# A change to a kernel

A Trainium2 kernel in raw Bass. Each change is traced through the code before it is run; then its result is given, and at the end why.

## The inputs

From the reference program:

~~~python
kernel_name = 'mk_flamingo_gated_d4_seqx_r8_c29ca9'
~~~

The reference program's inputs, by name, type and shape:

~~~text
x: float32 [16, 56, 256]
ctx_512: float32 [16, 1500, 64]
g_xattn: float32 [4]
g_ffn: float32 [4]
L0_xattn_Wq: float32 [256, 256]
L0_xattn_Wkv_expand: float32 [512, 64]
L0_xattn_Wout: float32 [256, 256]
L0_ffn_Wg: float32 [16, 256]
L0_ffn_W1: float32 [16, 176, 256]
L0_ffn_W2: float32 [16, 256, 176]
L0_ffn_W3: float32 [16, 176, 256]
L0_ffn_W1s: float32 [352, 256]
L0_ffn_W2s: float32 [256, 352]
L0_ffn_W3s: float32 [352, 256]
L1_xattn_Wq: float32 [2048, 256]
L1_xattn_w_kc_q: float32 [16, 128, 192]
L1_xattn_w_kc_kv: float32 [16, 128, 64]
L1_xattn_W_qr: float32 [16, 192, 64]
L1_xattn_W_kr: float32 [16, 64, 64]
L1_xattn_Wo: float32 [256, 2048]
L1_ffn_weight: float8_e4m3fn [256, 256]
L1_ffn_weight_scale: float32 []
L1_ffn_input_scale: bfloat16 []
L2_xattn_Wq: float32 [2048, 256]
L2_xattn_w_kc_q: float32 [16, 128, 192]
L2_xattn_w_kc_kv: float32 [16, 128, 64]
L2_xattn_W_qr: float32 [16, 192, 64]
L2_xattn_W_kr: float32 [16, 64, 64]
L2_xattn_Wo: float32 [256, 2048]
L2_ffn_router_w: float32 [256, 8]
L2_ffn_gate_w: float32 [8, 256, 512]
L2_ffn_up_w: float32 [8, 256, 512]
L2_ffn_down_w: float32 [8, 512, 256]
L3_xattn_Wq: float32 [2048, 256]
L3_xattn_w_kc_q: float32 [16, 128, 192]
L3_xattn_w_kc_kv: float32 [16, 128, 64]
L3_xattn_W_qr: float32 [16, 192, 64]
L3_xattn_W_kr: float32 [16, 64, 64]
L3_xattn_Wo: float32 [256, 2048]
L3_ffn_router_w: float32 [16, 256]
L3_ffn_expert_bias: float32 [16]
L3_ffn_gate_proj: float32 [16, 256, 224]
L3_ffn_up_proj: float32 [16, 256, 224]
L3_ffn_down_proj: float32 [16, 224, 256]
~~~

## The kernel

This version passes the check below. Parts that the changes do not touch are left out, as marked.

~~~python
from contextlib import ExitStack
import numpy as np
import concourse.bass as bass
from concourse import mybir
FP32 = mybir.dt.float32
F32R = mybir.dt.float32r
BF16 = mybir.dt.bfloat16
U8 = mybir.dt.uint8
I32 = mybir.dt.int32
ALU = mybir.AluOpType
ACT = mybir.ActivationFunctionType
AX = mybir.AxisListType
B, S, H, L, D = 16, 56, 256, 1500, 64
NH, K, CQ = 16, 128, 192
T = B * S
NT = T // 128
KC = H // 128
HALF = T // 2
NP = NH // 2
KP = 125
NC = L // KP
SB = 500
NS = L // SB
CG = NC // NS
# ... lines 25 to 35 stand in the diff
        self.eng, self.sem, self.n = eng, sem, 0
    def mark(self, ins):
        self.n += 1
        ins.then_inc(self.sem, 1)
    def link(self, ins):
        self.mark(ins)
        self.eng.wait_ge(self.sem, self.n)
# ... lines 43 to 55 left out
        for sem in self.sets[1 - self.turn][:self.used[1 - self.turn]]:
# ... lines 57 to 66 left out
    def sb(self, name, shape, dt=FP32):
        return self.stack.enter_context(self.nc.sbuf_tensor(f"{self.name}_{name}", shape, dt))
    def sem(self, name):
        if not self.started:
            self.started = True
            self.semaphores.start()
        return self.semaphores.take()
# ... lines 74 to 77 left out
def load_inputs(nc, G):
    with Stage(nc, "load") as st:
        loaded, k0_done, tanh_done = st.sem("loaded"), st.sem("k0_done"), st.sem("tanh_done")
        k0 = st.sb("k0", [128, T])
        with nc.Block() as block:
            @block.sync
            def _(sp):
                Stage.semaphores.clear_earlier(sp)
                for dst, src in ((G["x"][:, :, :], G["x_in"]), (G["ident"][:, :], G["ident_in"]),
                                 (G["v0"][:, :, :], G["ctx0N"]), (k0[0:64, :], G["ctx0T"]), (k0[64:128, :], G["ctx0T"]),
                                 (G["gate"][:, 0:4], G["g_xattn"].broadcast_to([128, 4])),
                                 (G["gate"][:, 4:8], G["g_ffn"].broadcast_to([128, 4]))):
# ... lines 90 to 95 left out
            def _(dve):
# ... lines 97 to 99 left out
                dve.tensor_tensor(G["k0"][:, 1, :], k0[:, :], G["k0"][:, 0, :].bitcast(FP32),
                                  ALU.subtract).then_inc(k0_done, 1)
class Rotation:
    def __init__(self, G, st):
        self.G = G
        self.cosT, self.sinT = st.sb("cosT", [128, L]), st.sb("sinT", [128, L])
        self.cosN, self.sinN = st.sb("cosN", [KP, NC * D]), st.sb("sinN", [KP, NC * D])
# ... lines 107 to 135 stand in the diff
        sp.dma_start(self.G["kvt_lo"][rows, :], self.lo[:, u, :].bitcast(FP32)).then_inc(self.out_t[u], 16)
    def wait_stored(self, sp):
        for u in range(2):
            sp.wait_ge(self.out_t[u], B // 4 * 32)
            sp.wait_ge(self.out_n[u], B // 4 * 16)
    def sines(self, pool, i, m, u):
        pool.wait_ge(self.in_n[u], i * 16 + 16)
        pool.tensor_tensor(self.cm[:, u], self.cn[:, u], self.sinN[:, :].unsqueeze(1).broadcast_to([KP, 2, NC * D]),
                           ALU.mult).then_inc(self.sin_n, 1)
        pool.wait_ge(self.in_t[u], i * 32 + 32)
        pool.tensor_tensor(self.cs[:, u, :], self.cs[:, u, :], self.sinT[:, :], ALU.mult).then_inc(self.sin_t, 1)
    def cosines(self, dve, i, m, u):
        dve.wait_ge(self.in_t[u], i * 32 + 32)
        dve.tensor_tensor(self.ct[:, u, :], self.ct[:, u, :], self.cosT[:, :], ALU.mult).then_inc(self.cos_t, 1)
# ... lines 150 to 178 stand in the diff
        if l == 0:
            shapes = {"wq": [HD, NH, H], "wk": [HD, NH, D], "wv": [HD, NH, D], "wo": [HD, NH, H]}
        else:
            shapes = {"wqr": [D, NH, CQ], "wkr": [D, NH, D], "wc": [K, NH, CQ] if l == 2 else [CQH, 2, NH, K],
                      "wq": [K, NH, H], "wv": [K, NH, D], "wo": [K, NH, H]}
        self.tiles = {n: st.sb(n, shape) for n, shape in shapes.items()}
        self.sources = {n: G[f"L{l}_{n}"] for n in shapes}
    def __getitem__(self, n):
        return self.tiles[n]
    def load(self, sp, loaded):
        for n, tile in self.tiles.items():
            sp.dma_start(tile[:], self.sources[n]).then_inc(loaded, 16)
    def wait(self, sp, loaded):
        sp.wait_ge(loaded, 16 * len(self.tiles))
def normalise(nc, G, name, W=None):
    x, xT, PS, ident = G["x"], G["xT"], G["PS"], G["ident"]
    with Stage(nc, name) as st:
# ... lines 196 to 201 left out
        with nc.Block() as block:
# ... lines 203 to 209 left out
            def _(dve):
# ... lines 211 to 217 left out
                dve.tensor_scalar(ve[:, :], mv[:, :, 1], EPS, None, ALU.add).then_inc(var_ready, 1)
# ... lines 219 to 224 left out
                for i in range(NT):
                    dve.tensor_scalar(xn[:, i, :], x[:, i, :], mv[:, i, 0:1], r[:, i:i + 1],
                                      ALU.subtract, ALU.mult).then_inc(xn_ready, 1)
# ... lines 228 to 244 left out
    PS = G["PS"]
# ... lines 246 to 280 left out
def fold_latent(nc, G, l, W, A, Bm, Q=None, N=None):
    PS = G["PS"]
# ... lines 283 to 371 left out
def queries(nc, G, l, A, q_all):
    PS, xT = G["PS"], G["xT"]
    with Stage(nc, f"q{l}") as st:
        q_ready, hi_done, lo_done = (st.sem(n) for n in ("q_ready", "hi_done", "lo_done"))
# ... lines 376 to 403 left out
def split_queries(block, PS, q_all, groups, q_ready, hi_done, lo_done):
# ... lines 405 to 409 left out
    def _(act):
        for n, (p, e) in enumerate(groups):
            act.wait_ge(q_ready, n + 1)
            for odd in range(2):
                src, hi, _ = places(n, p, e, odd)
                act.activation(hi, src, ACT.Copy).then_inc(hi_done, 1)
    @block.vector
    def _(dve):
        for n, (p, e) in enumerate(groups):
            dve.wait_ge(hi_done, 2 * n + 2)
            for odd in range(2):
                src, hi, lo = places(n, p, e, odd)
                dve.tensor_tensor(lo, src, hi.bitcast(FP32), ALU.subtract).then_inc(lo_done, 1)
def rotated_queries(nc, G, Q, N, q_all):
    PS, xT = G["PS"], G["xT"]
    with Stage(nc, "q2") as st:
# ... lines 426 to 429 left out
        tables, big_ready, mul_done, rot_done, q_ready, hi_done, lo_done = (
# ... lines 431 to 433 left out
        with nc.Block() as block:
# ... lines 435 to 476 left out
            def _(act):
                act.activation(xs[:, 0], xT[:, :, :], ACT.Copy).then_inc(x_high, 1)
                for g in range(len(units) // 2):
                    act.wait_ge(q_ready, 2 * g + 2)
                    for odd in range(2):
                        src, hi, _ = places(g, odd)
                        act.activation(hi, src, ACT.Copy).then_inc(hi_done, 1)
            @block.vector
            def _(dve):
                def lows(g):
                    dve.wait_ge(hi_done, 2 * g + 2)
                    for odd in range(2):
                        src, hi, lo = places(g, odd)
# ... lines 490 to 512 left out
def attend_short(nc, G, q_all, ctxT):
    PS, ident, k0, v0 = G["PS"], G["ident"], G["k0"], G["v0"]
    SCALE = float(H // NH) ** -0.5
    W0 = 4 * 128
    with Stage(nc, "att0") as st:
# ... lines 518 to 521 left out
        mx, rs = st.sb("mx", [128, 2, NT]), st.sb("rs", [128, 2, NT])
# ... lines 523 to 526 left out
        mask_in, s_ready, masked, maxed, centred, exp_done, summed, inverted = (
            st.sem(n) for n in ("mask_in", "s_ready", "masked", "maxed", "centred", "exp_done", "summed", "inverted"))
        q_in = [st.sem(f"q_in{s}") for s in range(2)]
        t_ready, t_copied, o_ready, o_scaled, c_ready, c_copied, placed = (
            st.sem(n) for n in ("t_ready", "t_copied", "o_ready", "o_scaled", "c_ready", "c_copied", "placed"))
        rot = Rotation(G, st)
# ... lines 533 to 537 left out
        with nc.Block() as block:
# ... lines 539 to 558 left out
            def _(pe):
                def scores(m, first):
                    for s in range(2):
                        pe.wait_ge(q_in[s], m * 16 + 16)
                        if not first:
                            pe.wait_ge(masked, 2 * m + s - 1)
                        for t in range(NT):
                            for part in range(2):
                                last = pe.matmul(PS[s][:, t * S:t * S + S], qst[:, s, 128 * t:128 * t + 128],
                                                 k0[:, part, bass.ds((2 * m + s) * S, S)],
                                                 start=part == 0, stop=part == 1)
                        last.then_inc(s_ready, 1)
# ... lines 571 to 606 left out
            def _(dve):
                dve.wait_ge(mask_in, 16)
                dve.wait_ge(rot.tables, 64)
                def step(i, m, u, first, fresh):
                    for s in range(2):
                        n = 2 * m + s + 1
                        dve.wait_ge(s_ready, n)
                        dve.tensor_tensor(p[s], PS[s][:, 0:NT * S].rearrange("p (t k) -> p t k", t=NT),
                                          mask[:, :, :], ALU.add).then_inc(masked, 1)
                        dve.wait_ge(masked, n)
                        dve.tensor_reduce(mx[:, s, :], p[s], AX.X, ALU.max).then_inc(maxed, 1)
                        dve.wait_ge(maxed, n)
                        dve.tensor_tensor(p[s], p[s], mx[:, s, :].unsqueeze(2).broadcast_to([128, NT, S]),
                                          ALU.subtract).then_inc(centred, 1)
                    rot.cosines(dve, i, m, u)
                    if not first:
                        rot.lows(dve, m - 1, 1 - u)
                    for s in range(2):
                        n = 2 * m + s + 1
                        dve.wait_ge(exp_done, n)
                        dve.tensor_reduce(rs[:, s, :], p[s], AX.X, ALU.add).then_inc(summed, 1)
                        dve.wait_ge(summed, n)
                        dve.reciprocal(rs[:, s, :], rs[:, s, :]).then_inc(inverted, 1)
                    for s in range(2):
                        n = 2 * m + s + 1
                        dve.wait_ge(inverted, n)
                        dve.wait_ge(o_ready, n)
# ... lines 634 to 640 stand in the diff
            def _(act):
                def step(i, m, u, first, fresh):
                    for s in range(2):
                        act.wait_ge(centred, 2 * m + s + 1)
                        act.activation(p[s], p[s], ACT.Exp, scale=SCALE).then_inc(exp_done, 1)
                    for s in range(2):
                        for g, (a, z) in enumerate(((0, W0), (W0, T))):
                            act.wait_ge(t_ready, 2 * (2 * m + s) + g + 1)
                            act.activation(pT[:, s, a:z], PS[2 + g][0:S, 0:z - a], ACT.Copy).then_inc(t_copied, 1)
                    for s in range(2):
                        if not first:
                            act.wait_ge(placed, 4 * m)
                        act.wait_ge(c_ready, 2 * m + s + 1)
                        for odd in range(2):
                            copy_context(act, PS[6 + s], cT[:, s], odd, c_copied)
                    rot.highs(act, i, m, u, fresh)
                pairs(act, step)
            @block.gpsimd
# ... lines 659 to 665 stand in the diff
                        pool.wait_ge(c_copied, 2 * (2 * m + s) + 2)
                        for odd in range(2):
                            place_context(pool, ctxT, cT[:, s], (2 * m + s) * S, odd, placed)
                            pool.wait_ge(placed, 2 * (2 * m + s) + odd + 1)
                def step(i, m, u, first, fresh):
                    rot.sines(pool, i, m, u)
                    if not first:
                        pool.wait_ge(rot.sin_t, m + 1)
                        place(m - 1)
                pairs(pool, step)
                pool.wait_ge(rot.sin_t, B // 2)
                place(B // 2 - 1)
def copy_context(act, bank, cT, odd, c_copied):
    n = (NT + 1 - odd) // 2
    tiles = cT.rearrange("p h s -> p (h s)").rearrange("p (t r) -> p t r", r=128)
    act.activation(tiles[:, odd:NT:2, :], bank[64 * odd:64 * odd + D, 0:128 * n].rearrange("p (t r) -> p t r", r=128),
                   ACT.Copy).then_inc(c_copied, 1)
def place_context(pool, ctxT, cT, at, odd, placed):
    pool.tensor_copy(ctxT[64 * odd:64 * odd + 64, :, bass.ds(at, S)],
                     cT.rearrange("p (h two) s -> p two h s", two=2)[:, odd]).then_inc(placed, 1)
# ... lines 686 to 762 stand in the diff
                    e, j = u // 6, u % 6
                    if not (known(b, 1) and u < 2):
# ... lines 765 to 907 stand in the diff
        o_ready, x_done = st.sem("o_ready"), st.sem("x_done")
        with nc.Block() as block:
            @block.sync
            def _(sp):
                Stage.semaphores.clear_earlier(sp)
            @block.tensor
            def _(pe):
                for t in range(NT):
                    for h in range(NP):
                        last = pe.matmul(PS[t][:, 0:H], ctxT[:, h, 128 * t:128 * t + 128], Bm[:, h, :],
# ... lines 918 to 920 left out
            def _(dve):
                for t in range(NT):
                    dve.wait_ge(o_ready, t + 1)
                    dve.scalar_tensor_tensor(x[:, t, :], PS[t][:, 0:H], G["tanh"][:, l:l + 1], x[:, t, :],
                                             ALU.mult, ALU.add).then_inc(x_done, 1)
def route(nc, G, l, E, top, kind, rows, groups_per_expert):
    PS, xT, ident = G["PS"], G["xT"], G["ident"]
    with Stage(nc, f"route{l}") as st:
# ... lines 929 to 933 left out
        comb, combT = st.sb("comb", [128, NT, rows]), st.sb("combT", [rows, T])
        in_w, lg_ready, to_exp, exp_done, chain, comb_ready, tr_ready, tr_copied, stored = (
            st.sem(n) for n in ("in_w", "lg_ready", "to_exp", "exp_done", "chain", "comb_ready", "tr_ready",
# ... lines 937 to 940 left out
        with nc.Block() as block:
            @block.sync
            def _(sp):
# ... lines 944 to 947 left out
                sp.dma_start(G["comb"][0:rows * groups_per_expert, :].rearrange("(e g) n -> e g n", e=rows),
                             combT[:, :].unsqueeze(1).broadcast_to([rows, groups_per_expert, T])).then_inc(stored, 16)
# ... lines 950 to 965 left out
            def _(act):
                act.wait_ge(to_exp, 1)
                act.activation(e[:, :, :], (lg if kind == "sigmoid" else e)[:, :, :], ACT.Exp,
                               scale=-1.0 if kind == "sigmoid" else 1.0).then_inc(exp_done, 1)
# ... lines 970 to 973 left out
            def _(dve):
# ... lines 975 to 1015 left out
                over = e if kind == "softmax" else key
# ... lines 1017 to 1020 left out
def experts(nc, G, l, chunks, group_rows, W):
    PS, xT, x, ident = G["PS"], G["xT"], G["x"], G["ident"]
    GU = 2 * KC * 128
    groups = 128 // group_rows
    with Stage(nc, f"moe{l}") as st:
        raw = st.sb("raw", [128, 2, GU + H])
# ... lines 1027 to 1188 left out
def quantised_linear(nc, G, W):
    PS, xT, x = G["PS"], G["xT"], G["x"]
    with Stage(nc, "fp8") as st:
# ... lines 1192 to 1194 left out
        rs, sw = st.sb("rs", [128, 1]), st.sb("sw", [128, 1])
# ... lines 1196 to 1198 left out
        with nc.Block() as block:
# ... lines 1200 to 1208 left out
            def _(dve):
# ... lines 1210 to 1221 left out
                dve.tensor_tensor(q[:, :, :], y[:, :, :], step[:, :, :], ALU.subtract).then_inc(q_ready, 1)
# ... lines 1223 to 1230 left out
                dve.tensor_tensor(wb[:, :, :], wv[:, :, :], w2[:, :, :], ALU.mult).then_inc(w_ready, 1)
                for t in range(NT):
                    dve.wait_ge(o_ready, t + 1)
                    dve.scalar_tensor_tensor(x[:, t, :], PS[t][:, 0:H], sw[:, :], x[:, t, :],
                                             ALU.mult, ALU.add).then_inc(x_done, 1)
# ... lines 1236 to 1244 left out
class Banks:
    def __init__(self, tensor):
        self.all = tensor[:, :]
    def __getitem__(self, i):
        return self.all[:, 512 * i:512 * i + 512]
MOE = {
# ... lines 1251 to 1253 left out
}
CHUNKS = {0: 25, 2: 32, 3: 28}
def program(nc, G, out):
    with ExitStack() as stack:
        def sb(name, shape, dt=FP32):
            return stack.enter_context(nc.sbuf_tensor(name, shape, dt))
# ... lines 1260 to 1266 stand in the diff
        G["ident"], G["gate"], G["tanh"] = sb("ident", [128, 128]), sb("gate", [128, 8]), sb("tanh", [128, 8])
        G["PS"] = Banks(stack.enter_context(nc.psum_tensor("banks", [128, 8 * 512], FP32)))
        Stage.semaphores = Semaphores(nc, stack)
        for l in range(4):
            attention(nc, G, l)
        feed_forward(nc, G, 3, None)
# ... lines 1273 to 1280 left out
def feed_forward(nc, G, l, W):
# ... lines 1282 to 1284 left out
    else:
        E, top, kind, rows, width = MOE[l]
        group_rows = np.gcd(width, 128).item()
        route(nc, G, l, E, top, kind, rows, width // group_rows)
        experts(nc, G, l, CHUNKS[l], group_rows, W)
def attention(nc, G, l):
    with Stage(nc, f"keep{l}") as keep:
        Bm = keep.sb("B", [128, NP, H])
        if l == 0:
            G["k0"], G["v0"] = keep.sb("k0", [128, 2, T], F32R), keep.sb("v0", [S, B, D])
# ... lines 1295 to 1316 left out
        with Stage(nc, f"ctx{l}") as st:
            ctxT = st.sb("ctxT", [128, NP, T])
# ... lines 1319 to 1397 left out
    arrays, G = {}, {}
    for name, a in laid_out({k: np.asarray(v) for k, v in inputs.items()}).items():
        arrays[f"{name}_dram"] = a
        G[name] = nc.dram_tensor(f"{name}_dram", a.shape, mybir.dt.from_np(a.dtype), kind="ExternalInput").ap()
# ... lines 1402 to 1405 left out
~~~

## The check

Each version is built for the chip and then run in the instruction-level simulator with its race detector on. The run must end, and the outputs must be finite and agree with the reference within bounds. A version can fail by a data race, a semaphore race, a deadlock, NaN or inf, wrong values, a read of memory that it has not written, or a refusal by the build. The simulator fills memory that was never written with NaN and refuses most reads of bytes that still belong to an earlier tile.

## Change 1, to the kernel above

~~~diff
--- before.py
+++ after.py
@@ -25,11 +25,10 @@
 CQH = CQ // 2
 EPS = 1e-5
 FP8_MAX = 448.0
-DV = D + 1
+DV = D + 2
 HH = NH // 2
 UNITS = 12
-PIECES = 2 * NT
-Q4 = L // 4
+PIECES = NS * NT
 PARTS = ((0, 0), (0, 1), (1, 0))
 class Count:
     def __init__(self, eng, sem):
@@ -107,29 +106,31 @@
         self.ct, self.cs = st.sb("ct", [128, 2, L]), st.sb("cs", [128, 2, L])
         self.hi, self.lo = st.sb("hi", [128, 2, L], F32R), st.sb("lo", [128, 2, L], F32R)
         self.cn, self.cm = st.sb("cn", [KP, 2, 2, NC * D]), st.sb("cm", [KP, 2, 2, NC * D])
-        self.vs = st.sb("vs", [KP, 2, 2, NC, DV])
+        self.vs = st.sb("vs", [KP, 2, 2, NC, 2, DV], F32R)
+        self.extra = st.sem("extra")
         self.tables = st.sem("tables")
         self.in_t, self.in_n = ([st.sem(f"{n}{u}") for u in range(2)] for n in ("in_t", "in_n"))
         self.out_t, self.out_n = ([st.sem(f"{n}{u}") for u in range(2)] for n in ("out_t", "out_n"))
-        (self.ones, self.sin_n, self.sin_t, self.cos_n, self.cos_t, self.sum_t, self.sum_n, self.hi_t, self.lo_t) = (
-            st.sem(n) for n in ("ones", "sin_n", "sin_t", "cos_n", "cos_t", "sum_t", "sum_n", "hi_t", "lo_t"))
+        (self.sin_n, self.sin_t, self.cos_n, self.cos_t, self.sum_t, self.sum_n, self.hi_t, self.hi_n, self.lo_t,
+         self.lo_n) = (st.sem(n) for n in ("sin_n", "sin_t", "cos_n", "cos_t", "sum_t", "sum_n", "hi_t", "hi_n",
+                                           "lo_t", "lo_n"))
     def load_tables(self, sp):
         for dst, src in ((self.cosT, "cosT"), (self.sinT, "sinT"), (self.cosN, "cosN"), (self.sinN, "sinN")):
             sp.dma_start(dst[:, :], self.G[src]).then_inc(self.tables, 16)
     def load(self, sp, m, u, fresh):
         if not fresh:
             sp.wait_ge(self.lo_t, m - 1)
-            sp.wait_ge(self.sum_n, 2 * m - 2)
+            sp.wait_ge(self.lo_n, m - 1)
         rows = bass.ds(m * 128, 128)
         sp.dma_start(self.cn[:, u], self.G["ctxN"][bass.ds(m * 2, 2)].rearrange("b p n -> p b n")
                      ).then_inc(self.in_n[u], 16)
         sp.dma_start(self.ct[:, u, :], self.G["ctxT"][rows, :]).then_inc(self.in_t[u], 16)
         sp.dma_start(self.cs[:, u, :], self.G["ctxTs"][rows, :]).then_inc(self.in_t[u], 16)
     def store(self, sp, m, u):
-        sp.wait_ge(self.ones, 1)
-        sp.wait_ge(self.sum_n, 2 * m + 2)
+        sp.wait_ge(self.extra, 3)
+        sp.wait_ge(self.lo_n, m + 1)
         sp.dma_start(self.G["kvn"][bass.ds(m * 2, 2)].rearrange("b p n -> p b n"),
-                     self.vs[:, u].rearrange("p b c d -> p b (c d)")).then_inc(self.out_n[u], 16)
+                     self.vs[:, u].rearrange("p b c h d -> p b (c h d)").bitcast(FP32)).then_inc(self.out_n[u], 16)
         sp.wait_ge(self.lo_t, m + 1)
         rows = bass.ds(m * 128, 128)
         sp.dma_start(self.G["kvt_hi"][rows, :], self.hi[:, u, :].bitcast(FP32)).then_inc(self.out_t[u], 16)
@@ -150,29 +151,36 @@
         dve.wait_ge(self.sin_n, m + 1)
         dve.tensor_tensor(self.cn[:, u], self.cn[:, u], self.cosN[:, :].unsqueeze(1).broadcast_to([KP, 2, NC * D]),
                           ALU.mult).then_inc(self.cos_n, 1)
-    def one_columns(self, pool):
-        pool.memset(self.vs[:, :, :, :, D:DV], 1.0).then_inc(self.ones, 1)
-    def sums(self, dve, i, m, u, fresh):
+    def extra_columns(self, pool):
+        parts = self.vs[:, :, :, :, :, :].rearrange("p u b c h d -> p (u b c) h d").bitcast(FP32)
+        pool.memset(parts[:, :, 0, D:D + 1], 1.0).then_inc(self.extra, 1)
+        pool.memset(parts[:, :, 0, D + 1:DV], 0.0).then_inc(self.extra, 1)
+        pool.memset(parts[:, :, 1, D:DV], 0.0).then_inc(self.extra, 1)
+    def sums(self, dve, m, u):
         dve.wait_ge(self.cos_t, m + 1)
         dve.wait_ge(self.sin_t, m + 1)
         dve.tensor_tensor(self.ct[:, u, :], self.ct[:, u, :], self.cs[:, u, :], ALU.add).then_inc(self.sum_t, 1)
         dve.wait_ge(self.cos_n, m + 1)
-        if not fresh:
-            dve.wait_ge(self.out_n[u], i * 16)
         cn, cm = (v[:, u].rearrange("p b (c e d) -> p (b c) e d", e=2, d=D // 2) for v in (self.cn, self.cm))
-        rows = self.vs[:, u].rearrange("p b c d -> p (b c) d")
         for e in range(2):
-            dve.tensor_tensor(rows[:, :, D // 2 * e:D // 2 * e + D // 2], cn[:, :, e], cm[:, :, 1 - e],
-                              ALU.add).then_inc(self.sum_n, 1)
+            dve.tensor_tensor(cn[:, :, e], cn[:, :, e], cm[:, :, 1 - e], ALU.add).then_inc(self.sum_n, 1)
     def highs(self, act, i, m, u, fresh):
         if not fresh:
             act.wait_ge(self.out_t[u], i * 32)
+            act.wait_ge(self.out_n[u], i * 16)
         act.wait_ge(self.sum_t, m + 1)
         act.activation(self.hi[:, u, :], self.ct[:, u, :], ACT.Copy).then_inc(self.hi_t, 1)
+        act.wait_ge(self.sum_n, m * 2 + 2)
+        act.activation(self.vs[:, u].rearrange("p b c h d -> p (b c) h d")[:, :, 0, 0:D],
+                       self.cn[:, u].rearrange("p b (c d) -> p (b c) d", d=D), ACT.Copy).then_inc(self.hi_n, 1)
     def lows(self, dve, m, u):
         dve.wait_ge(self.hi_t, m + 1)
         dve.tensor_tensor(self.lo[:, u, :], self.ct[:, u, :], self.hi[:, u, :].bitcast(FP32),
                           ALU.subtract).then_inc(self.lo_t, 1)
+        dve.wait_ge(self.hi_n, m + 1)
+        parts = self.vs[:, u].rearrange("p b c h d -> p (b c) h d")
+        dve.tensor_tensor(parts[:, :, 1, 0:D], self.cn[:, u].rearrange("p b (c d) -> p (b c) d", d=D),
+                          parts[:, :, 0, 0:D].bitcast(FP32), ALU.subtract).then_inc(self.lo_n, 1)
 class FoldWeights:
     def __init__(self, G, st, l):
         HD = H // NH
@@ -634,7 +642,7 @@
                         dve.tensor_tensor(oc[:, s, 0:NT, :], PS[4 + s][:, 0:NT * D].rearrange("p (t d) -> p t d", t=NT),
                                           rs[:, s, :].unsqueeze(2).broadcast_to([128, NT, D]),
                                           ALU.mult).then_inc(o_scaled, 1)
-                    rot.sums(dve, i, m, u, fresh)
+                    rot.sums(dve, m, u)
                 pairs(dve, step)
                 rot.lows(dve, B // 2 - 1, 1)
             @block.scalar
@@ -659,7 +667,7 @@
             def _(pool):
                 pool.memset(oc[:, :, NT, :], 0.0).then_inc(pad_done, 1)
                 pool.memset(pw[:, :, NT * S:], 0.0).then_inc(pad_done, 1)
-                rot.one_columns(pool)
+                rot.extra_columns(pool)
                 pool.wait_ge(rot.tables, 64)
                 def place(m):
                     for s in range(2):
@@ -686,77 +694,98 @@
 def attend_long(nc, G, l, ctxT):
     PS = G["PS"]
     with Stage(nc, f"att{l}") as st:
-        kh, kl = st.sb("kh", [128, 4, L], F32R), st.sb("kl", [D + 2, 4, L], F32R)
-        v = st.sb("v", [KP, 4, NC, DV])
-        q, qm = st.sb("q", [128, 4, NH * S], F32R), st.sb("qm", [D + 2, 4, NH * S], F32R)
-        p = st.sb("p", [KP, 3, 2, HALF])
-        top = st.sb("top", [128, 2, NT, 2])
-        nm = st.sb("nm", [128, 2, NT])
-        nmh, nml = st.sb("nmh", [NT, 2, 128], F32R), st.sb("nml", [NT, 2, 128], F32R)
-        rr = st.sb("rr", [D + 1, 4, HALF])
-        cu, rsb = st.sb("cu", [128, 2, HALF]), st.sb("rsb", [128, 2, HALF])
-        qk_in, v_in, m_in = ([st.sem(f"{n}{s}") for s in range(4)] for n in ("qk_in", "v_in", "m_in"))
-        ones, st_ready, exp_done, pv_done, mx_ready, mx_done, nm_ready, nt_ready, high_done, low_done = (
-            st.sem(n) for n in ("ones", "st_ready", "exp_done", "pv_done", "mx_ready", "mx_done", "nm_ready", "nt_ready",
-                                "high_done", "low_done"))
-        cu_done, rr_done, placed = (st.sem(n) for n in ("cu_done", "rr_done", "placed"))
-        rs_out = st.sem("rs_out")
-        rs_in = [st.sem(f"rs_in{n}") for n in range(4)]
+        kh, kl = st.sb("kh", [128, 4, L], F32R), st.sb("kl", [D + 1, 2, L], F32R)
+        v = st.sb("v", [KP, 2, NC, 2, DV], F32R)
+        q, qm = st.sb("q", [128, 4, NH * S], F32R), st.sb("qm", [D + 1, 2, NH * S], F32R)
+        raw = st.sb("raw", [KP, 3, 2, HALF])
+        hi, lo = st.sb("hi", [KP, 3, 2, HALF], F32R), st.sb("lo", [KP, 3, 2, HALF], F32R)
+        top, nm = st.sb("top", [128, 2, NT, NS]), st.sb("nm", [128, 2, NT])
+        nmh = st.sb("nmh", [NT, 2, 128], F32R)
+        cu, rsb = st.sb("cu", [D + 1, 4, HALF]), st.sb("rsb", [D, 2, T])
+        rin, rout = st.sb("rin", [128, 2, NT]), st.sb("rout", [128, 2, NT])
+        qk_in = [st.sem(f"qk_in{s}") for s in range(4)]
+        kl_in, v_in, m_in, rs_in = ([st.sem(f"{n}{s}") for s in range(2)] for n in ("kl_in", "v_in", "m_in", "rs_in"))
+        ones, st_ready, exp_done, hi_done, dve_low, pool_low, pv_done, mx_ready, mx_done = (
+            st.sem(n) for n in ("ones", "st_ready", "exp_done", "hi_done", "dve_low", "pool_low", "pv_done", "mx_ready",
+                                "mx_done"))
+        nm_ready, nt_ready, high_done, cu_done, sum_out, sum_in, inverted, rs_out, placed = (
+            st.sem(n) for n in ("nm_ready", "nt_ready", "high_done", "cu_done", "sum_out", "sum_in", "inverted",
+                                "rs_out", "placed"))
         def emit(eng, batch):
             for s in range(4):
-                batch(0, s, s, False)
+                batch(s, s, 2)
             with eng.Fori(1, B // 4 - 1) as i:
                 for s in range(4):
-                    batch(i, s, i * 4 + s, False)
+                    batch(s, i * 4 + s, 2)
             for s in range(4):
-                batch(B // 4 - 1, s, B - 4 + s, s == 3)
-        def landed(s, b):
-            return (b - s % 4) * 8 + 32
+                batch(s, B - 4 + s, min(2, 3 - s))
         def known(n, least):
             return isinstance(n, int) and n < least
+        def of_four(s, b, each):
+            return (b - s % 4) * (each // 4) + each
+        def of_two(s, b, each):
+            return (b - s % 2) * (each // 2) + each
+        def by_pool(u):
+            return u % 4 == 3
+        def wait_lows(eng, b, u):
+            n = (u + 1) // 4
+            eng.wait_ge(dve_low, 9 * b + u + 1 - n)
+            if n or not known(b, 1):
+                eng.wait_ge(pool_low, 3 * b + n)
         with nc.Block() as block:
             @block.sync
             def _(sp):
                 Stage.semaphores.clear_earlier(sp)
-                sp.wait_ge(ones, 1)
-                def load(s, b):
+                def load_heads(b):
+                    s = b % 4
                     for half in range(2):
                         sp.dma_start(kh[64 * half:64 * half + 64, s, :].bitcast(FP32),
                                      G["kvt_hi"][b * D:b * D + D, :]).then_inc(qk_in[s], 16)
-                    rows = G["q"][b]
-                    sp.dma_start(q[:, s, :].bitcast(FP32), rows).then_inc(qk_in[s], 16)
-                    sp.dma_start(qm[0:D, s, :].bitcast(FP32), rows[0:D, :]).then_inc(qk_in[s], 16)
-                    sp.dma_start(kl[0:D, s, :].bitcast(FP32),
-                                 G["kvt_lo"][b * D:b * D + D, :]).then_inc(qk_in[s], 16)
-                    sp.dma_start(v[:, s].rearrange("p c d -> p (c d)"), G["kvn"][b]).then_inc(v_in[s], 16)
-                def shifts(s, b):
-                    sp.wait_ge(low_done, b + 1)
-                    for r, part in enumerate((nmh, nml)):
-                        sp.dma_start(qm[D + r:D + r + 1, s, :].rearrange("o (t p) -> o t p", t=NT).bitcast(FP32),
-                                     part[:, s % 2, :].bitcast(FP32)).then_inc(m_in[s], 16)
-                def scales(e, s, b):
-                    hh = 2 * b + e
-                    sp.wait_ge(rr_done, hh + 1)
+                    sp.dma_start(q[:, s, :].bitcast(FP32), G["q"][b]).then_inc(qk_in[s], 16)
+                    sp.wait_ge(qk_in[s], of_four(s, b, 48))
+                def load_rest(b):
+                    s = b % 2
+                    sp.dma_start(qm[0:D, s, :].bitcast(FP32), G["q"][b][0:D, :]).then_inc(kl_in[s], 16)
+                    sp.dma_start(kl[0:D, s, :].bitcast(FP32), G["kvt_lo"][b * D:b * D + D, :]).then_inc(kl_in[s], 16)
+                    sp.dma_start(v[:, s].rearrange("p c h d -> p (c h d)").bitcast(FP32), G["kvn"][b]).then_inc(v_in[s], 16)
+                def shifts(b):
+                    s = b % 2
+                    sp.wait_ge(high_done, b + 1)
+                    sp.dma_start(qm[D:D + 1, s, :].rearrange("o (t p) -> o t p", t=NT).bitcast(FP32),
+                                 nmh[:, s, :].bitcast(FP32)).then_inc(m_in[s], 16)
+                def scales(b):
+                    s = b % 2
+                    sp.wait_ge(cu_done, 2 * b + 2)
+                    sp.dma_start(G["rs"][2 * b:2 * b + 2, :],
+                                 cu[D:D + 1, 2 * s:2 * s + 2, :]).then_inc(sum_out, 16)
+                    sp.wait_ge(sum_out, 16 * b + 16)
+                    sp.dma_start(rin[:, s, :], G["rs"][2 * b:2 * b + 2, :].rearrange("e (p t) -> (e p) t", t=NT)
+                                 ).then_inc(sum_in, 16)
+                    sp.wait_ge(inverted, b + 1)
+                    sp.dma_start(G["rs"][2 * b:2 * b + 2, :].rearrange("e (p t) -> (e p) t", t=NT), rout[:, s, :]
+                                 ).then_inc(rs_out, 16)
+                    sp.wait_ge(rs_out, 16 * b + 16)
                     if b >= 2:
-                        sp.wait_ge(placed, hh - 3)
-                    sp.dma_start(G["rs"][hh:hh + 1, :], rr[D:D + 1, hh % 4, :]).then_inc(rs_out, 16)
-                    sp.wait_ge(rs_out, 16 * hh + 16)
-                    sp.dma_start(rsb[64 * e:64 * e + 64, s % 2, :],
-                                 G["rs"][hh:hh + 1, :].broadcast_to([64, HALF])).then_inc(rs_in[hh % 4], 16)
-                load(0, 0)
-                load(1, 1)
-                shifts(0, 0)
+                        sp.wait_ge(placed, 2 * b - 2)
+                    sp.dma_start(rsb[:, s, :], G["rs"][2 * b:2 * b + 2, :].rearrange("e n -> (e n)").unsqueeze(0)
+                                 .broadcast_to([D, T])).then_inc(rs_in[s], 16)
+                load_heads(0)
+                load_heads(1)
+                sp.wait_ge(ones, 1)
+                load_rest(0)
+                shifts(0)
                 for b in range(B):
                     if b:
                         sp.wait_ge(pv_done, UNITS * b)
+                    if b < B - 1:
+                        load_rest(b + 1)
                     if b < B - 2:
-                        load((b + 2) % 4, b + 2)
+                        load_heads(b + 2)
                     if b:
-                        scales(1, (b - 1) % 4, b - 1)
-                    scales(0, b % 4, b)
+                        scales(b - 1)
                     if b < B - 1:
-                        shifts((b + 1) % 4, b + 1)
-                scales(1, 3, B - 1)
+                        shifts(b + 1)
+                scales(B - 1)
             @block.tensor
             def _(pe):
                 def scores(s, b, u):
@@ -765,143 +794,185 @@
                         pe.wait_ge(exp_done, UNITS * b + u - 1)
                     for part in range(2):
                         if u == 0 and part == 1:
-                            pe.wait_ge(m_in[s], landed(s, b))
+                            pe.wait_ge(kl_in[s % 2], of_two(s, b, 32))
+                            pe.wait_ge(m_in[s % 2], of_two(s, b, 16))
                         for c in (2 * j, 2 * j + 1):
-                            k, rhs = (kh[:, s, :], q[:, s, :]) if part == 0 else (kl[:, s, :], qm[:, s, :])
+                            k, rhs = (kh[:, s, :], q[:, s, :]) if part == 0 else (kl[:, s % 2, :], qm[:, s % 2, :])
                             last = pe.matmul(PS[2 * (u % 2) + c % 2][0:KP, 0:HALF], k[:, KP * c:KP * c + KP],
                                              rhs[:, HALF * e:HALF * e + HALF], start=part == 0, stop=part == 1)
                     last.then_inc(st_ready, 1)
                 def top_scores(s, b, n):
-                    t, h = n // 2, n % 2
+                    t, c = n // NS, n % NS
                     if n == 0:
-                        pe.wait_ge(qk_in[s], (b - s) * 20 + 80)
+                        pe.wait_ge(qk_in[s], of_four(s, b, 48))
                         if not known(b, 1):
-                            pe.wait_ge(low_done, b)
-                    if not (known(b, 1) and n == 0):
-                        pe.wait_ge(mx_done, PIECES * b + n)
-                    for c in range(2):
-                        o = (2 * h + c) * Q4
-                        last = pe.matmul(PS[6 + c][:, 0:Q4 + 1], q[:, s, 128 * t:128 * t + 128],
-                                         kh[:, s, min(o, L - Q4 - 1):min(o, L - Q4 - 1) + Q4 + 1], start=True, stop=True)
-                    last.then_inc(mx_ready, 1)
+                            pe.wait_ge(high_done, b)
+                    if not (known(b, 1) and n < 2):
+                        pe.wait_ge(mx_done, PIECES * b + n - 1)
+                    pe.matmul(PS[6 + (PIECES * s + n) % 2][:, 0:SB], q[:, s, 128 * t:128 * t + 128],
+                              kh[:, s, SB * c:SB * c + SB], start=True, stop=True).then_inc(mx_ready, 1)
                 def turn(s, b):
                     pe.wait_ge(nm_ready, b + 1)
-                    pe.matmul(PS[6][0:NT, 0:128], nm[:, s % 2, :], G["ident"][:, :], start=True,
-                              stop=True).then_inc(nt_ready, 1)
-                def weigh(s, b, u):
+                    pe.matmul(PS[6 + (PIECES * s + PIECES) % 2][0:NT, 0:128], nm[:, s % 2, :], G["ident"][:, :],
+                              start=True, stop=True).then_inc(nt_ready, 1)
+                def weigh_high(s, b, u):
                     e, j = u // 6, u % 6
-                    pe.wait_ge(exp_done, UNITS * b + u + 1)
+                    pe.wait_ge(hi_done, UNITS * b + u + 1)
                     if u == 0:
-                        pe.wait_ge(v_in[s], (b - s) * 4 + 16)
+                        pe.wait_ge(v_in[s % 2], of_two(s, b, 16))
                     if j == 0 and not known(b, 1):
                         pe.wait_ge(cu_done, 2 * b + e - 1)
-                        pe.wait_ge(rr_done, 2 * b + e - 1)
                     for c in (2 * j, 2 * j + 1):
-                        last = pe.matmul(PS[4 + e][0:DV, 0:HALF], v[:, s, c, :], p[:, u % 3, c % 2, :],
-                                         start=c == 0, stop=c == NC - 1)
+                        for part in range(2):
+                            pe.matmul(PS[4 + e][0:DV, 0:HALF], v[:, s % 2, c, part, :], hi[:, u % 3, c % 2, :],
+                                      start=c == part == 0, stop=False)
+                def weigh_low(s, b, u):
+                    e, j = u // 6, u % 6
+                    wait_lows(pe, b, u)
+                    for c in (2 * j, 2 * j + 1):
+                        last = pe.matmul(PS[4 + e][0:DV, 0:HALF], v[:, s % 2, c, 0, :], lo[:, u % 3, c % 2, :],
+                                         start=False, stop=c == NC - 1)
                     last.then_inc(pv_done, 1)
-                def batch(i, s, b, last):
+                def batch(s, b, left):
                     for u in range(UNITS):
-                        if u < UNITS - 1:
-                            scores(s, b, u + 1)
-                        elif not last:
-                            scores((s + 1) % 4, b + 1, 0)
-                        if not last and u < NT:
-                            top_scores((s + 1) % 4, b + 1, 2 * u)
-                        if not last and u == 8:
+                        if u < UNITS - 2:
+                            scores(s, b, u + 2)
+                        elif left:
+                            scores((s + 1) % 4, b + 1, u + 2 - UNITS)
+                        pieces = ()
+                        if u < 9 and left:
+                            pieces = [((s + 1) % 4, b + 1, n) for n in (2 * u + 3, 2 * u + 4)]
+                        elif u >= 10 and left > 1:
+                            pieces = [((s + 2) % 4, b + 2, n) for n in ((0, 1) if u == 10 else (2,))]
+                        for piece in pieces[0:1]:
+                            top_scores(*piece)
+                        weigh_high(s, b, u)
+                        if u == 9 and left:
                             turn((s + 1) % 4, b + 1)
-                        weigh(s, b, u)
-                        if not last and u < NT:
-                            top_scores((s + 1) % 4, b + 1, 2 * u + 1)
+                        for piece in pieces[1:2]:
+                            top_scores(*piece)
+                        weigh_low(s, b, u)
                 for n in range(PIECES):
                     top_scores(0, 0, n)
                 turn(0, 0)
+                for n in range(3):
+                    top_scores(1, 1, n)
                 scores(0, 0, 0)
+                scores(0, 0, 1)
                 emit(pe, batch)
             @block.vector
             def _(dve):
-                def tops(s, b, over):
-                    for n in over:
-                        dve.wait_ge(mx_ready, PIECES * b + n + 1)
-                        dve.tensor_reduce(top[:, s % 2, n // 2, n % 2:n % 2 + 1],
-                                          PS.all[:, 6 * 512:8 * 512].rearrange("p (c k) -> p c k", c=2)[:, :, 0:Q4 + 1],
-                                          AX.XY, ALU.max).then_inc(mx_done, 1)
+                def tops(s, b, n):
+                    dve.wait_ge(mx_ready, PIECES * b + n + 1)
+                    dve.tensor_reduce(top[:, s % 2, n // NS, n % NS:n % NS + 1], PS[6 + (PIECES * s + n) % 2][:, 0:SB],
+                                      AX.X, ALU.max).then_inc(mx_done, 1)
                 def shift(s, b):
                     dve.wait_ge(mx_done, PIECES * b + PIECES)
                     dve.tensor_reduce(nm[:, s % 2, :], top[:, s % 2], AX.X, ALU.max, negate=True).then_inc(nm_ready, 1)
-                def low(s, b):
-                    dve.wait_ge(high_done, b + 1)
-                    if not known(b, 2):
-                        dve.wait_ge(m_in[(s + 2) % 4], landed(s + 2, b - 2))
-                    dve.tensor_tensor(nml[:, s % 2, :], PS[6][0:NT, 0:128], nmh[:, s % 2, :].bitcast(FP32),
-                                      ALU.subtract).then_inc(low_done, 1)
-                def scale(e, s, b):
-                    dve.wait_ge(pv_done, UNITS * b + 6 * e + 6)
-                    if not known(b, 2):
-                        dve.wait_ge(placed, 2 * b + e - 3)
-                    dve.reciprocal(rr[D:D + 1, (2 * s + e) % 4, :], PS[4 + e][D:D + 1, 0:HALF]).then_inc(rr_done, 1)
-                def batch(i, s, b, last):
-                    if not known(b, 1):
-                        scale(1, s - 1, b - 1)
-                    if not last:
-                        tops((s + 1) % 4, b + 1, range(0, 10))
-                    scale(0, s, b)
-                    if not last:
-                        tops((s + 1) % 4, b + 1, range(10, PIECES))
-                        shift((s + 1) % 4, b + 1)
-                        low((s + 1) % 4, b + 1)
-                tops(0, 0, range(PIECES))
+                def low(b, u):
+                    dve.wait_ge(hi_done, UNITS * b + u + 1)
+                    if not (known(b, 1) and u < 3):
+                        dve.wait_ge(pv_done, UNITS * b + u - 2)
+                    dve.tensor_tensor(lo[:, u % 3], raw[:, u % 3], hi[:, u % 3].bitcast(FP32),
+                                      ALU.subtract).then_inc(dve_low, 1)
+                def invert(s, b):
+                    dve.wait_ge(sum_in, 16 * b + 16)
+                    dve.reciprocal(rout[:, s % 2, :], rin[:, s % 2, :]).then_inc(inverted, 1)
+                def batch(s, b, left):
+                    for u in range(UNITS):
+                        if u < 9 and left:
+                            tops((s + 1) % 4, b + 1, 2 * u + 3)
+                        elif u >= 10 and left > 1:
+                            tops((s + 2) % 4, b + 2, 2 * u - 20)
+                        if u < UNITS - 1:
+                            if not by_pool(u + 1):
+                                low(b, u + 1)
+                        elif left:
+                            low(b + 1, 0)
+                        if u == 6 and not known(b, 1):
+                            invert(s + 1, b - 1)
+                        if u < 9 and left:
+                            tops((s + 1) % 4, b + 1, 2 * u + 4)
+                        elif u == 10 and left > 1:
+                            tops((s + 2) % 4, b + 2, 1)
+                        if u == 8 and left:
+                            shift((s + 1) % 4, b + 1)
+                for n in range(PIECES):
+                    tops(0, 0, n)
                 shift(0, 0)
+                for n in range(3):
+                    tops(1, 1, n)
                 low(0, 0)
                 emit(dve, batch)
-                scale(1, 3, B - 1)
+                invert(1, B - 1)
             @block.scalar
             def _(act):
                 def exps(b, u):
                     act.wait_ge(st_ready, UNITS * b + u + 1)
                     if not (known(b, 1) and u < 3):
-                        act.wait_ge(pv_done, UNITS * b + u - 2)
+                        bb, uu = (b, u - 3) if u >= 3 else (b - 1, u + UNITS - 3)
+                        wait_lows(act, bb, uu)
                     a = 2 * (u % 2)
-                    act.activation(p[:, u % 3],
+                    act.activation(raw[:, u % 3],
                                    PS.all[0:KP, a * 512:a * 512 + 1024].rearrange("p (c k) -> p c k", c=2)[:, :, 0:HALF],
                                    ACT.Exp).then_inc(exp_done, 1)
+                    act.wait_ge(exp_done, UNITS * b + u + 1)
+                    if not (known(b, 1) and u < 3):
+                        act.wait_ge(pv_done, UNITS * b + u - 2)
+                    act.activation(hi[:, u % 3], raw[:, u % 3], ACT.Copy).then_inc(hi_done, 1)
                 def numerators(e, s, b):
                     act.wait_ge(pv_done, UNITS * b + 6 * e + 6)
                     if not known(b, 2):
                         act.wait_ge(placed, 2 * b + e - 3)
-                    act.activation(cu[64 * e:64 * e + 64, s % 2, :], PS[4 + e][0:D, 0:HALF],
-                                   ACT.Copy).then_inc(cu_done, 1)
+                    act.activation(cu[:, (2 * s + e) % 4, :], PS[4 + e][0:D + 1, 0:HALF], ACT.Copy).then_inc(cu_done, 1)
                 def high(s, b):
                     act.wait_ge(nt_ready, b + 1)
                     if not known(b, 2):
-                        act.wait_ge(m_in[(s + 2) % 4], landed(s + 2, b - 2))
-                    act.activation(nmh[:, s % 2, :], PS[6][0:NT, 0:128], ACT.Copy).then_inc(high_done, 1)
-                def batch(i, s, b, last):
-                    for u in range(1, UNITS):
-                        exps(b, u)
-                        if u == 9 and not last:
-                            high((s + 1) % 4, b + 1)
+                        act.wait_ge(m_in[s % 2], of_two(s, b - 2, 16))
+                    act.activation(nmh[:, s % 2, :], PS[6 + (PIECES * s + PIECES) % 2][0:NT, 0:128],
+                                   ACT.Copy).then_inc(high_done, 1)
+                def batch(s, b, left):
+                    for u in range(UNITS):
                         if u == 1 and not known(b, 1):
-                            numerators(1, s - 1, b - 1)
+                            numerators(1, s + 1, b - 1)
                         if u == 7:
                             numerators(0, s, b)
-                    if not last:
-                        exps(b + 1, 0)
+                        if u < UNITS - 1:
+                            exps(b, u + 1)
+                        elif left:
+                            exps(b + 1, 0)
+                        if u == 9 and left:
+                            high((s + 1) % 4, b + 1)
                 high(0, 0)
                 exps(0, 0)
                 emit(act, batch)
                 numerators(1, 3, B - 1)
             @block.gpsimd
             def _(pool):
-                pool.memset(kl[D:D + 2, :, :].bitcast(FP32), 1.0).then_inc(ones, 1)
-                def place(e, s, b):
-                    pool.wait_ge(cu_done, 2 * b + e + 1)
-                    pool.wait_ge(rs_in[(2 * b + e) % 4], b // 2 * 16 + 16)
-                    a, r = (m[64 * e:64 * e + 64, s % 2, :].rearrange("p (h s) -> p h s", s=S) for m in (cu, rsb))
-                    pool.tensor_tensor(ctxT[64 * e:64 * e + 64, :, b * S:b * S + S], a, r, ALU.mult).then_inc(placed, 1)
+                pool.memset(kl[D:D + 1, :, :].bitcast(FP32), 1.0).then_inc(ones, 1)
+                def low(b, u):
+                    pool.wait_ge(hi_done, UNITS * b + u + 1)
+                    if UNITS * b + u >= 3:
+                        pool.wait_ge(pv_done, UNITS * b + u - 2)
+                    pool.tensor_tensor(lo[:, u % 3], raw[:, u % 3], hi[:, u % 3].bitcast(FP32),
+                                       ALU.subtract).then_inc(pool_low, 1)
+                def place(b, lows):
+                    s = b % 2
+                    pool.wait_ge(pool_low, lows)
+                    pool.wait_ge(rs_in[s], b // 2 * 16 + 16)
+                    for e in range(2):
+                        a, r = (m.rearrange("p (h s) -> p h s", s=S)
+                                for m in (cu[0:D, 2 * s + e, :], rsb[:, s, HALF * e:HALF * e + HALF]))
+                        pool.tensor_tensor(ctxT[64 * e:64 * e + 64, :, b * S:b * S + S], a, r,
+                                           ALU.mult).then_inc(placed, 1)
+                        pool.wait_ge(placed, 2 * b + e + 1)
                 for b in range(B):
-                    for e in range(2):
-                        place(e, b % 4, b)
+                    for u in range(UNITS):
+                        if by_pool(u):
+                            low(b, u)
+                    if b:
+                        place(b - 1, 3 * b + 3)
+                place(B - 1, 3 * B)
 def project_out(nc, G, l, Bm, ctxT):
     PS, x = G["PS"], G["x"]
     with Stage(nc, f"out{l}") as st:
@@ -1260,7 +1331,7 @@
         G["comb"] = nc.dram_tensor("comb_rows", [19 * 11, T], FP32, kind="Internal").ap()
         G["kvt_hi"] = nc.dram_tensor("kvt_hi", [B * D, L], FP32, kind="Internal").ap()
         G["kvt_lo"] = nc.dram_tensor("kvt_lo", [B * D, L], FP32, kind="Internal").ap()
-        G["kvn"] = nc.dram_tensor("kvn", [B, KP, NC * DV], FP32, kind="Internal").ap()
+        G["kvn"] = nc.dram_tensor("kvn", [B, KP, NC * 2 * DV], FP32, kind="Internal").ap()
         G["rs"] = nc.dram_tensor("rs_rows", [2 * B, HALF], FP32, kind="Internal").ap()
         G["q"] = nc.dram_tensor("q_rows", [B, 128, NH * S], FP32, kind="Internal").ap()
         G["x"], G["xT"] = sb("x", [128, NT, H]), sb("xT", [128, KC, T])
~~~

### Trace

1. The hunks in order.
- Constants: `DV` 65 to 66, `PIECES` 14 to `NS * NT` = 21, `Q4` removed.
- `Rotation`: `vs` gains a high/low axis in F32R; `ones` gives way to `extra`, `hi_n`, `lo_n`; `sums` now adds in place into `cn`; `highs` and `lows` also split `cn` into `vs`.
- `attend_short`: the calls `rot.sums(dve, m, u)` and `rot.extra_columns(pool)`.
- `attend_long`: `kl`, `qm`, `v` drop to two slots; `p` becomes `raw`, `hi`, `lo`; `nml` and `rr` go; `rin`, `rout` come; banks 6/7 alternate per piece; Pool takes lows of units 3, 7, 11.
- `program`: `kvn` rows grow to NC*2*DV = 1584.

2. Is every byte of `vs` written before `store`? The three memsets cover column 64 of part 0 (1.0), column 65 of part 0 and columns 64:66 of part 1 (0.0), for both u. ACT writes part 0 columns 0:64 and DVE part 1. `store` waits `extra` 3 and `lo_n` m+1; `lows` waited `hi_n` m+1 first. Complete.

3. Reuse in `Rotation`. For m = 2, `load` waits `lo_n` 1, which is `lows(0)`. That follows `hi_n` 1, hence both adds of m = 0 and ACT's read of `cn`. `highs` waits `out_n[u]` at i*16 before refilling `vs`, and DVE's part follows through `hi_n`. The in-place add touches `cn[e]` and `cm[1 - e]` only, so the second add does not see the first. `sum_n` gains 2 per m and the wait is m*2+2. No cycle: `highs(m-1)` ends ACT's step m-1, before DVE's `lows` in step m needs it.

4. Space in att0, per partition. Rotation: tables 12000 + 6144, ct/cs 24000, hi/lo 24000, cn/cm 24576, vs 25344, together 116064. Printed neighbours: ctxT 28672, B 8192, k0 7168, v0 4096, x and xT 14336, small 576; running total 179104. The uses imply about 7168 each for qst, pT, cT, 4096 for oc, 1568 for mask, roughly 3.7 KB for pw: near 210.1 KB against about 212,800 bytes. Several of those declarations are left out, so the total cannot be closed exactly; growth is 12864 and the estimate fits narrowly. In attend_long the tiles total 118128, with ctxT, B and base about 170 KB, which fits.

5. Banks 6/7. Piece n of slot s uses parity (s+n)%2; `turn` uses (s+1)%2. Batch 1: n = 3 waits `mx_done` 21+2 = 23, so n = 1, same bank, is read. n = 0 of batch b waits `mx_done` 21b-1, so n = 19 of b-1 is read, and `high_done` b, so the turn before it in that bank is copied. n = 1 waits 21b, covering n = 20 in the other bank. `turn` waits `nm_ready`, which follows all 21 maxima. At s = 3 to 0 the parity goes from turn bank 0 to bank 0, consistent.

6. Piece coverage: u 0..8 gives 3..20, u = 10 gives 0 and 1, u = 11 gives 2, on PE and DVE alike. The prologue supplies batch 0 wholly and 0..2 of batch 1. `left` is 2, 2, 1, 0 for b = 12..15, so b+2 stops at 15.

7. Low counts. `wait_lows` at u = 8: n = 2, `dve_low` 9b+7; DVE units 0,1,2,4,5,6,8 are seven. At u = 11: 9 and 3. For exps(b+1, 0) it asks uu = 9: 8 and 2; right.
Three-slot reuse: exps(u) rewrites `raw` after low(u-3), whose `hi_done` wait covers the Copy's read too. `hi` waits `pv_done` 12b+u-2, which is unit u-3; `lo` the same on DVE and Pool. The Copy waits its own `exp_done`, so the same-engine read is fenced.

8. Accumulation: `start=c == part == 0` is true only for c = 0, part 0; the last low stops at c = 11. The product is vh*hi + vl*hi + vh*lo, and column 64 sums hi + lo. Nothing else writes bank 4+e within the group. The reused bank waits `cu_done` 2b+e-1, the (e, b-1) copy. The Trainium skill says a matmul without `first_mm` adds where bits are set, and only the group's first opens it. The dropped `nml` changes the shift alike in numerator and denominator, so it cancels.

9. Two-slot loads. `load_rest(b+1)` follows `pv_done` 12b, so batch b-1's readers of `kl`, `qm`, `v` are done. `kl_in` rises 32 per use, and of_two(0, 2, 32) = 64 for the second. `m_in`: high(b=2) waits of_two(0, 0, 16) = 16, the first DMA. `load_heads(b+2)` replaces b-2, also finished; of_four(0, 4, 48) = 96. Only complete counts are waited for.

10. Can sync, PE, ACT, DVE and Pool deadlock? In batch 0, PE at u = 10 needs `m_in[1]` for batch 1. That needs high(1), on ACT at u = 9 after exps(10), whose scores PE issued at u = 8; exps(10) waits `pv_done` 8, already issued. `nt_ready` comes from PE u = 9, `nm_ready` from DVE u = 8. In batch b, sync's `scales(b-1)` stands before `shifts(b+1)`: it needs numerators(1, b-1) at ACT u = 1 and `invert` at DVE u = 6, and neither needs shifts(b+1). Pool's `place(b-1)` comes after low(b, 11), so it does not hold weigh_low(b, 11). numerators(0, b) wait `placed` 2b-3, which is (b-2, 0), placed in Pool's batch b-1 from sync's iteration b-1. No cycle.

11. The reciprocal round trip. Sum rows go to `rs`, `sum_out` is waited, `rin` loads, DVE inverts, `inverted` b+1 releases the write-back, `rs_out` is waited, then the broadcast. Each DMA on the dependent chain is semaphore-separated, as the Trainium skill requires for DMAs touching the same bytes. 896 = 128*7 matches `rin`, and element order is preserved. `rsb` waits `placed` 2b-2, which is (b-2, 1). The cu source [1, 2, 448] against [2, 448] differs in rank; the old `shifts` paired [1, 7, 128] with [7, 128] in a version that built, so a unit leading dimension is accepted.

12. Operand legality. Pool reads `raw`, `hi`, `lo`, `cu`, `rsb`, all SBUF, both inputs from partition 0; it never touches PSUM. Output widths 448 and 500 fp32 stay inside one bank. Pool writing F32R is new; whether the builder rejects it is not visible, though DVE writes F32R the same way. `kl` row 64 is memset before `ones` and `load_rest` writes rows 0:64 only.

13. Weighing. No count, bank or slot fails. The remaining risks are att0's narrow space and Pool's F32R output. The riskiest new access is the overwrite of `raw[:, u % 3]` under two low-producing engines, closed by `wait_lows(act, bb, uu)`. The forecast is a pass.

Verdict before the run: it passes the check (chance of passing: 76 in 100).

### Result

The version passed the check. It also gave the right result on a Trainium2 chip.

## Why change 1 passed

A near version failed with a data race:

~~~text
RaceCondition: Serialization hazard (Pool instruction with Q7 core 4 writing SBUF partitions 64-79 then Pool instruction with Q7 core 0 writing SBUF partitions 64-79): the earlier instruction is Pool instruction #115 and engine Pool is only synchronized with Pool instructions through #114 when the current instruction issues; two Q7 cores both reading, or both writing, the same 16 SBUF partitions at the same time can corrupt data and hang the Pool engine (seen on trn2 hardware). Make the Pool engine wait for the earlier instruction's completion before it issues the current one.
Earlier instruction:
[cut]
~~~

From that version to this one:

~~~diff
--- before.py
+++ after.py
@@ -957,6 +957,7 @@
                     pool.tensor_tensor(lo[:, u % 3], raw[:, u % 3], hi[:, u % 3].bitcast(FP32),
                                        ALU.subtract).then_inc(pool_low, 1)
-                def place(b):
+                def place(b, lows):
                     s = b % 2
+                    pool.wait_ge(pool_low, lows)
                     pool.wait_ge(rs_in[s], b // 2 * 16 + 16)
                     for e in range(2):
@@ -965,4 +966,5 @@
                         pool.tensor_tensor(ctxT[64 * e:64 * e + 64, :, b * S:b * S + S], a, r,
                                            ALU.mult).then_inc(placed, 1)
+                        pool.wait_ge(placed, 2 * b + e + 1)
                 for b in range(B):
                     for u in range(UNITS):
@@ -970,6 +972,6 @@
                             low(b, u)
                     if b:
-                        place(b - 1)
-                place(B - 1)
+                        place(b - 1, 3 * b + 3)
+                place(B - 1, 3 * B)
 def project_out(nc, G, l, Bm, ctxT):
     PS, x = G["PS"], G["x"]
~~~

The riskiest place is Pool's queue, where instructions that reach partitions 64-79 from different start partitions now alternate. `low` writes `lo[:, u % 3]` over 125 partitions from partition 0, so core 4 serves 64-79. `place` at e = 1 writes `ctxT[64 * e:64 * e + 64, ...]`, which starts at 64, so core 0 serves 64-79.

The rule is the message's: two cores must not both write (or both read) the same 16 partitions while the earlier instruction is unfinished. The GPSIMD page agrees that consecutive Pool instructions are no barrier between cores.

The near version lacked both waits. Its message has core 4 writing 64-79, then core 0. The likely pair is `low(b, 11)` (#115) and `place` at e = 1, since the e = 0 write uses only cores 0-3.

`pool.wait_ge(pool_low, lows)` closes that. `place(b - 1, 3 * b + 3)` follows 3(b + 1) lows, so the count is exact, and the last call has 3B. `pool.wait_ge(placed, 2 * b + e + 1)` closes the reverse order, e = 1 then the next `low`; dropping it alone is not run.

The `kl[D:D + 1]` memset also puts core 0 on partition 64. The first `low` comes after it through `ones`, `load_rest(0)`, `kl_in`, the scores and `hi_done`.

The trace in hindsight. The forecast was right, but its decisive risk was missed: no step compares the cores of consecutive Pool instructions, and both `pool.wait_ge(pool_low, lows)` and the `placed` wait inside `place` go unexamined.

Step 12 is false in "Pool reads `raw`, `hi`, `lo`": `low` reads `raw` and `hi` and writes `lo`. It notes inputs "from partition 0" but omits the output start of 64 at e = 1.

Step 13 is false in "The remaining risks are att0's narrow space and Pool's F32R output": the core hazard was a third, and the near version failed by it.

The counts in steps 5 to 11 recompute correctly. Step 4's att0 estimate rests on left-out declarations; the pass settles that it fits, and that Pool's F32R output and step 11's DMA shapes build.

To carry over. When a change makes Pool alternate between instructions whose operands start at different partitions, work out which core serves each 16-partition group in each, and require a Pool wait on the earlier instruction's completion wherever the cores differ, in both orders.
